# A change to a kernel

A Trainium2 kernel in raw Bass. Each change is traced through the code before it is run; then its result is given, and at the end why.

## The inputs

From the reference program:

~~~python
kernel_name = 'mk_decoder_postln_d1_seqx_r8_446e17'
~~~

The reference program's inputs, by name, type and shape:

~~~text
x: float32 [4, 256, 512]
ctx_4096: float32 [4, 1601, 512]
L0_attn_Wq: float32 [512, 512]
L0_attn_bq: float32 [512]
L0_attn_Wk: float32 [512, 512]
L0_attn_bk: float32 [512]
L0_attn_Wv: float32 [512, 512]
L0_attn_bv: float32 [512]
L0_attn_Wo: float32 [512, 512]
L0_attn_bo: float32 [512]
L0_xattn_Wq: float32 [512, 4096]
L0_xattn_bq: float32 [4096]
L0_xattn_Wkv: float32 [512, 2048]
L0_xattn_bkv: float32 [2048]
L0_xattn_Wo: float32 [4096, 512]
L0_xattn_bo: float32 [512]
L0_ffn_base_W: float32 [512, 512]
L0_ffn_gate_W: float32 [28, 512]
L0_ffn_lora_A: float32 [28, 8, 512]
L0_ffn_lora_B: float32 [28, 512, 8]
~~~

## The kernel

This version passes the check below. Parts that the changes do not touch are left out, as marked.

~~~python
from contextlib import ExitStack
import numpy as np
import concourse.bass as bass
from concourse import mybir
F32 = mybir.dt.float32
F32R = mybir.dt.float32r
BF16 = mybir.dt.bfloat16
U32 = mybir.dt.uint32
ALU = mybir.AluOpType
ACT = mybir.ActivationFunctionType
AX = mybir.AxisListType
P = 128
B, S, D = 4, 256, 512
DC = D // P
TB = S // P
NH, DH = 32, 16
HB = P // DH
NM = NH // HB
XH, XKV, XD = 32, 8, 128
G = XH // XKV
NP = XKV // 2
LK = 1601
KT = (LK + P - 1) // P
LAST = LK - (KT - 1) * P
LKP = LK + 1
NE, RANK = 28, 8
ER = NE * RANK
LORA_SCALING = 16 / 8
GA = NE + ER
EPS = 1e-5
NEG = -1.0e30
XSCALE = 1.0 / float(np.sqrt(XD))
SSCALE = 1.0 / float(np.sqrt(DH))
KCH = [(0, 400), (400, 400), (800, 400), (1200, 402)]
MCH = [((0, 400), (400, 400), 400), ((800, 402), (1200, 402), 401)]
PIECES = 4
CTX_PIECES = [(0, 400), (400, 800), (800, 1200), (1200, LK)]
WKV_AT = (3, 5, 7, 9)
JOBS = [("K", 0, j) for j in range(4)] + [("Q", 0, g) for g in range(G)] \
    + [("K", 1, j) for j in range(4)] + [("Q", 1, g) for g in range(G)] + [("V", 0, t) for t in range(KT)]
NJ = len(JOBS)
HALVES = 4
NT = HALVES * KT
QH = 2 * S
RING = 3
assert (NJ + NT) % RING == 0 and NT % 2 == 0
PAIRS = 8
MXU = HALVES * (PAIRS + 1) + 1
MAX_AT = (10, 12, 14, 16, 18, 20, 22, 24)
C_ID, C_HM, C_IOTA, C_EPS, C_BK, C_BV, C_BQ = 0, 128, 136, 164, 165, 173, 181
C_N = C_BQ + XH
def at(turn, per_turn, n):
    return turn * per_turn + (per_turn + n)
def build(nc, x, x_t, ctx_t, ws, wkv, wq, wo, bo_s, bo_x, wb, wga, wlb, rope, consts, bmask, out, nb=B):
    with ExitStack() as ctx:
        def sb(name, shape, dt=F32, stack=ctx):
            return stack.enter_context(nc.sbuf_tensor(name, shape, dt))
        def sem(name):
            return ctx.enter_context(nc.semaphore(name))
        cst = sb("cst", [P, C_N])
# ... lines 61 to 65 left out
        xres = sb("xres", [P, TB, D])
        xt = sb("xt", [P, DC, S])
# ... lines 68 to 72 left out
        stage = sb("stage", [P, DC * 512])
        wkvh = sb("wkvh", [P, DC, 512], F32R)
        wkvl = sb("wkvl", [P, DC, 512], F32R)
        ident = cst[:, C_ID:C_ID + P]
        with ExitStack() as st:
            wsb = sb("wsb", [P, 3077], stack=st)
            rp = sb("rp", [P, 2, S], stack=st)
            bos = sb("bos", [P, D], stack=st)
            qr = sb("qr", [P, S], stack=st)
            kr = sb("kr", [P, S], stack=st)
            t1 = sb("t1", [P, S], stack=st)
            t2 = sb("t2", [P, S], stack=st)
            qm = sb("qm", [P, 2, S], stack=st)
            vx = sb("vx", [P, TB, HB * (P + DH)], stack=st)
            pn = sb("pn", [P, 3, 384], stack=st)
            pt = sb("pt", [P, 2, 384], stack=st)
            nmx = sb("nmx", [P, 3, 2], stack=st)
            sm = sb("sm", [P, 3, 2], stack=st)
            rsm = sb("rsm", [P, 3, 2], stack=st)
            ots = sb("ots", [P, S], stack=st)
        with ExitStack() as st:
            wbt = sb("wbt", [P, DC, D], stack=st)
            wgat = sb("wgat", [P, DC, GA], stack=st)
            wlbt = sb("wlbt", [P, 2, D], stack=st)
            box = sb("box", [P, D], stack=st)
# ... lines 98 to 109 left out
            gate = sb("gate", [P, TB, NE], stack=st)
            hg = sb("hg", [P, TB, ER], stack=st)
            hgt = sb("hgt", [P, TB, 2, P], stack=st)
        kh = sb("kh", [P, 2, LKP], F32R)
        kl = sb("kl", [P, 2, LKP], F32R)
        vh = sb("vh", [P, KT, 256], F32R)
        vl = sb("vl", [P, KT, 256], F32R)
# ... lines 117 to 129 left out
        bank = [ctx.enter_context(nc.psum_tensor(f"bank{i}", [P, 512], F32)) for i in range(RING)]
        mx = ctx.enter_context(nc.psum_tensor("mx", [P, 2, 512], F32))
        pv = ctx.enter_context(nc.psum_tensor("pv", [P, 2, 512], F32))
        dn = ctx.enter_context(nc.psum_tensor("dn", [P, 512], F32))
        s_bank = [mx[:, 0, :], mx[:, 1, :], bank[2][:, :]]
        c_ld, c_set, phase, passed = (sem(n) for n in ("c_ld", "c_set", "phase", "passed"))
        x_ld, f_ld, stage_ld, split, stored = (sem(n) for n in ("x_ld", "f_ld", "stage_ld", "split", "stored"))
        split_hi, split_lo, xr_ok = sem("split_hi"), sem("split_lo"), sem("xr_ok")
        ln, ln_sd, xt_ps, xt_ok = (sem(n) for n in ("ln", "ln_sd", "xt_ps", "xt_ok"))
        f_mm, f_v, f_e, f_t, f_tc, f_o = (sem(n) for n in ("f_mm", "f_v", "f_e", "f_t", "f_tc", "f_o"))
        w_ld, s_qkv, s_rope, s_vz = (sem(n) for n in ("w_ld", "s_qkv", "s_rope", "s_vz"))
        s_qm, s_sc, s_mx, s_exp, s_rs, s_pn = (sem(n) for n in ("s_qm", "s_sc", "s_mx", "s_exp", "s_rs", "s_pn"))
        s_tp, s_ptc, s_pv, s_ot, s_y, s_res = (sem(n) for n in ("s_tp", "s_ptc", "s_pv", "s_ot", "s_y", "s_res"))
        wq_ld, wo_ld, wo_used = sem("wq_ld"), [sem("wo_ld0"), sem("wo_ld1")], sem("wo_used")
        job, job_hi, job_lo = sem("job"), sem("job_hi"), sem("job_lo")
        mx_mm, mx_free, m4_ok, mt_mm, shift_ok = (sem(n) for n in ("mx_mm", "mx_free", "m4_ok", "mt_mm", "shift_ok"))
        sc_mm, exp_ok, hi_ok, lo_ok, sum_ok, pv_mm = (sem(n) for n in ("sc_mm", "exp_ok", "hi_ok", "lo_ok", "sum_ok", "pv_mm"))
        den_mm, rden_ok, on_ok, ot_ok = (sem(n) for n in ("den_mm", "rden_ok", "on_ok", "ot_ok"))
        N_STAGE = 4 + NP
        N_CONST = 2 * 16
        N_ROPE = 8
        N_LN = 9
        N_FV = 7 + 4 + 2 * TB + 1 + TB
        def held(eng):
            eng.sem_inc(passed, 1)
        def all_meet(eng, b, k):
            held(eng)
            eng.drain().then_inc(phase, 1)
            eng.wait_ge(phase, b * 15 + 5 * (k + 1))
            held(eng)
        block = ctx.enter_context(nc.Block())
        @block.sync
        def _(sp):
            sp.dma_start(cst[:, :], consts).then_inc(c_ld, 16)
            sp.dma_start(blockm[:, :, :], bmask).then_inc(c_ld, 16)
            for s_, n in ((x_ld, 64), (f_ld, 64), (stage_ld, 16 * N_STAGE), (w_ld, 16), (wq_ld, 32),
                          (wo_ld[0], 32), (wo_ld[1], 32), (stored, 16)):
                sp.sem_inc(s_, n)
            sp.dma_start(stage[:, :], wkv[0]).then_inc(stage_ld, 16)
            with sp.Fori(0, nb) as b:
                sp.dma_start(xres[:, :, :], x[b]).then_inc(x_ld, 16)
                sp.dma_start(xt[:, :, :], x_t[b]).then_inc(x_ld, 16)
                sp.dma_start(rp[:, :, :], rope).then_inc(x_ld, 16)
                sp.dma_start(bos[:, :], bo_s).then_inc(x_ld, 16)
                with sp.Fori(0, NM) as m:
                    t = b * NM + m
                    sp.wait_ge(s_y, at(t, 2, 0))
                    held(sp)
                    sp.wait_ge(s_ot, at(t, 1, 0))
                    held(sp)
                    sp.wait_ge(s_rope, at(t, N_ROPE, 0))
                    sp.dma_start(wsb[:, :], ws[m]).then_inc(w_ld, 16)
                    sp.wait_ge(split, at(b, N_STAGE, 1) + m)
                    sp.dma_start(stage[:, 0:LK], ctx_t[b, m]).then_inc(stage_ld, 16)
                all_meet(sp, b, 0)
                with sp.Fori(0, NP) as p:
                    t = b * NP + p
                    for kv in range(2):
                        sp.wait_ge(job, at(t, NJ, 0) if kv == 0 else at(t, NJ, 8))
                        sp.dma_start(wqb[:, :, :], wq[2 * p + kv]).then_inc(wq_ld, 16)
                    sp.wait_ge(split, at(b, N_STAGE, 5) + p)
                    sp.dma_start(stage[:, :], wkv[p + 1]).then_inc(stage_ld, 16)
                    for c in range(4):
                        sp.wait_ge(wo_used, at(t, 4, c - 1))
                        sp.dma_start(wob[:, c % 2, :, :], wo[4 * p + c]).then_inc(wo_ld[c % 2], 16)
                all_meet(sp, b, 1)
                sp.dma_start(wbt[:, :, :], wb).then_inc(f_ld, 16)
                sp.dma_start(wgat[:, :, :], wga).then_inc(f_ld, 16)
                sp.dma_start(wlbt[:, :, :], wlb).then_inc(f_ld, 16)
                sp.dma_start(box[:, :], bo_x).then_inc(f_ld, 16)
                sp.wait_ge(ln, at(b, 3 * N_LN, 3 * N_LN))
                sp.dma_start(out[b], xres[:, :, :]).then_inc(stored, 16)
                sp.wait_ge(stored, at(b, 16, 16))
                all_meet(sp, b, 2)
        @block.gpsimd
        def _(pool):
            nc.gpsimd.memset(ones[:, :], 1.0).then_inc(c_set, 1)
            nc.gpsimd.memset(negones[:, :].bitcast(F32), -1.0).then_inc(c_set, 1)
            nc.gpsimd.memset(ctxh[:, :, LK:LKP].bitcast(F32), 0.0).then_inc(c_set, 1)
            nc.gpsimd.memset(ctxl[:, :, LK:LKP].bitcast(F32), 0.0).then_inc(c_set, 1)
            nc.gpsimd.memset(identb[:, :], 0.0).then_inc(c_set, 1)
            nc.gpsimd.memset(maskb[:, :], 0.0).then_inc(c_set, 1)
            pool.wait_ge(c_set, 6)
            nc.gpsimd.affine_select(out=identb[:, :], in_=identb[:, :], compare_op=ALU.not_equal, fill=1.0,
                                    base=0, pattern=[[-1, P]], channel_multiplier=1).then_inc(c_set, 1)
            nc.gpsimd.affine_select(out=maskb[:, :], in_=maskb[:, :], compare_op=ALU.is_ge, fill=NEG,
                                    base=0, pattern=[[-1, P]], channel_multiplier=1).then_inc(c_set, 1)
            pool.sem_inc(split, N_STAGE)
            pool.sem_inc(sum_ok, HALVES * (KT - 1))
            wstage = stage[:, :].rearrange("p (c n) -> p c n", c=DC)
            def low_part(k, lo, hi, src, n):
                pool.wait_ge(split_hi, n * PIECES + k + 1)
                part = nc.gpsimd.tensor_tensor(lo, src, hi, ALU.subtract)
                part.then_inc(split_lo, 1)
                if k == PIECES - 1:
                    pool.wait_ge(split_lo, (n + 1) * PIECES)
                    pool.sem_inc(split, 1)
            for k in range(PIECES):
                low_part(k, wkvl[:, k, :], wkvh[:, k, :], wstage[:, k, :], 0)
            with pool.Fori(0, nb) as b:
                with pool.Fori(0, DC) as c:
                    for k, (a, z) in enumerate(CTX_PIECES):
                        low_part(k, ctxl[:, c, a:z], ctxh[:, c, a:z], stage[:, a:z], b * N_STAGE + c + 1)
                all_meet(pool, b, 0)
                with pool.Fori(0, NP) as p:
                    t = b * NP + p
                    for h in range(HALVES):
                        acc = psm[:, h % 2, :]
                        pool.wait_ge(den_mm, at(t, HALVES, h - 1))
                        for i in range(1, KT):
                            n = LAST if i == KT - 1 else P
                            g = h * KT + i
                            pool.wait_ge(exp_ok, at(t, NT, g + 1))
                            if i == 1:
                                add = nc.gpsimd.tensor_tensor(acc, p32[:, (g - 1) % 2, :], p32[:, g % 2, :], ALU.add)
                            else:
                                pool.wait_ge(sum_ok, at(t, HALVES * (KT - 1), h * (KT - 1) + i - 1))
                                add = nc.gpsimd.tensor_tensor(acc[0:n], acc[0:n], p32[0:n, g % 2, :], ALU.add)
                            add.then_inc(sum_ok, 1)
                            if h == 1 and i in WKV_AT:
                                k = WKV_AT.index(i)
                                low_part(k, wkvl[:, k, :], wkvh[:, k, :], wstage[:, k, :], b * N_STAGE + 5 + p)
                all_meet(pool, b, 1)
                all_meet(pool, b, 2)
        def sums_after(g):
            h, i = divmod(g, KT)
            return h * (KT - 1) + max(i, 1)
        def add_bv(act, t, p, h):
            act.wait_ge(on_ok, at(t, HALVES, h + 1))
            held(act)
            nc.scalar.activation(ot[:, 2 * h:2 * h + 2, :], ot[:, 2 * h:2 * h + 2, :], ACT.Identity,
                                 bias=cst[:, bass.ds(2 * p + (C_BV + h // 2), 1)]).then_inc(ot_ok, 1)
        @block.scalar
        def _(act):
            for s_, n in ((ln_sd, 3), (xt_ok, 4), (f_e, 1), (f_tc, 4), (s_exp, 2 * HB), (s_ptc, HB), (s_ot, 1),
                          (job_hi, NJ), (exp_ok, NT), (hi_ok, NT), (ot_ok, HALVES)):
                act.sem_inc(s_, n)
            act.wait_ge(c_ld, N_CONST)
            def deviation(b, k):
                act.wait_ge(ln, at(b, 3 * N_LN, N_LN * k + 6))
                nc.scalar.activation(rstd[:, :], mv[:, :, 1], ACT.Sqrt, bias=cst[:, C_EPS:C_EPS + 1]).then_inc(ln_sd, 1)
            def copy_xt(b, k):
                for tb in range(TB):
                    act.wait_ge(xt_ps, at(b, 2 * TB, TB * k + tb + 1))
                    nc.scalar.activation(xt[:, :, tb * P:(tb + 1) * P],
                                         bank[tb][:, :].rearrange("p (c n) -> p c n", c=DC), ACT.Copy).then_inc(xt_ok, 1)
            def high_part(hi, src):
                nc.scalar.activation(hi, src, ACT.Copy).then_inc(split_hi, 1)
# ... lines 278 to 281 left out
            with act.Fori(0, nb) as b:
                with act.Fori(0, NM) as m:
                    t = b * NM + m
                    act.wait_ge(s_y, at(t, 2, 0))
                    for h in range(HB + 2):
                        if h < HB:
                            act.wait_ge(s_mx, at(t, 2 * HB, 2 * h + 2))
# ... lines 289 to 303 left out
                            a, z = CTX_PIECES[h // 2]
                            high_part(ctxh[:, bass.ds(m, 1), a:z], stage[:, a:z].unsqueeze(1))
                    act.wait_ge(s_pv, at(t, HB, HB))
                    nc.scalar.activation(ots[:, :], dn[:, 0:S], ACT.Identity, bias=wsb[:, 3076:3077]).then_inc(s_ot, 1)
                deviation(b, 0)
                copy_xt(b, 0)
                all_meet(act, b, 0)
                with act.Fori(0, NP) as p:
                    t = b * NP + p
                    for j, (kind, kv, i) in enumerate(JOBS):
# ... lines 314 to 348 left out
                        if i == KT - 1 and h >= 1:
                            add_bv(act, t, p, h - 1)
                    add_bv(act, t, p, HALVES - 1)
                all_meet(act, b, 1)
                deviation(b, 1)
                copy_xt(b, 1)
                act.wait_ge(f_v, at(b, N_FV, 7))
# ... lines 356 to 358 left out
                    for k, n in enumerate((P, ER - P)):
                        nc.scalar.activation(hgt[0:n, tb, k, :], pv[0:n, tb, k * P:(k + 1) * P], ACT.Copy).then_inc(f_tc, 1)
                deviation(b, 2)
                all_meet(act, b, 2)
        @block.vector
        def _(dve):
            for s_, n in ((ln, 3 * N_LN), (f_v, N_FV), (s_rope, N_ROPE), (s_qm, HB), (s_mx, 2 * HB), (s_rs, HB),
# ... lines 366 to 369 left out
            def layernorm(b, k, add):
                def done(n):
                    dve.wait_ge(ln, at(b, 3 * N_LN, N_LN * k + n))
                for tb in range(TB):
                    add(tb).then_inc(ln, 1)
                done(2)
                for tb in range(TB):
                    nc.vector.bn_stats(stats[:, tb, :], xres[:, tb, :]).then_inc(ln, 1)
                done(4)
                held(dve)
                for tb in range(TB):
                    nc.vector.bn_aggr(mv[:, tb, :], stats[:, tb, :]).then_inc(ln, 1)
                dve.wait_ge(ln_sd, at(b, 3, k + 1))
                nc.vector.reciprocal(rstd[:, :], rstd[:, :]).then_inc(ln, 1)
                done(7)
                for tb in range(TB):
                    nc.vector.tensor_scalar(xres[:, tb, :], xres[:, tb, :], mv[:, tb, 0:1], rstd[:, tb:tb + 1],
                                            ALU.subtract, ALU.mult).then_inc(ln, 1)
            with dve.Fori(0, nb) as b:
                nc.vector.memset(vx[:, :, :], 0.0).then_inc(s_vz, 1)
                dve.wait_ge(s_vz, b + 1)
                dve.wait_ge(x_ld, at(b, 64, 64))
                held(dve)
                with dve.Fori(0, NM) as m:
                    t = b * NM + m
                    dve.wait_ge(w_ld, at(t, 16, 16))
                    dve.wait_ge(s_qm, at(t, HB, 0))
                    for k, (dst, base) in enumerate(((qr, 0), (kr, 1))):
                        dve.wait_ge(s_qkv, at(t, 3, k + 1))
                        if k == 0:
                            dve.wait_ge(s_rope, at(t, N_ROPE, 0))
                        else:
                            dve.wait_ge(s_rope, at(t, N_ROPE, 3))
                            dve.wait_ge(s_sc, at(t, HB, 0))
                        for q, (tmp, c0) in enumerate(((t1, 0), (t2, S))):
                            nc.vector.scalar_tensor_tensor(tmp[:, :], bank[k][:, c0:c0 + S],
                                                           wsb[:, 3072 + 2 * k + q:3073 + 2 * k + q], rp[:, q, :],
                                                           ALU.add, ALU.mult).then_inc(s_rope, 1)
                        dve.wait_ge(s_rope, at(t, N_ROPE, 3 * k + 2))
                        nc.vector.tensor_tensor(dst[:, :], t1[:, :], t2[:, :], ALU.add).then_inc(s_rope, 1)
                    dve.wait_ge(s_qkv, at(t, 3, 3))
                    dve.wait_ge(s_pv, at(t, HB, 0))
                    for tb in range(TB):
                        nc.vector.tensor_copy(vx[:, tb, :].rearrange("p (h x) -> p h x", h=HB)[:, :, 0:DH],
# ... lines 414 to 436 left out
                            for qb, (a, z) in enumerate(((0, 128), (128, 384))):
                                nc.vector.tensor_scalar(pn[:, k % 3, a:z], pn[:, k % 3, a:z], rsm[:, k % 3, qb:qb + 1],
                                                        None, ALU.mult).then_inc(s_pn, 1)
                    for tb in range(TB):
                        dve.wait_ge(s_y, at(t, 2, tb + 1))
                        dve.wait_ge(s_res, at(t, 2, tb - 1))
                        nc.vector.tensor_tensor(xres[:, tb, :], xres[:, tb, :], bank[tb][:, :], ALU.add).then_inc(s_res, 1)
                dve.wait_ge(s_res, at(b * NM + (NM - 1), 2, 2))
                layernorm(b, 0, lambda tb: nc.vector.tensor_tensor(xres[:, tb, :], xres[:, tb, :], bos[:, :], ALU.add))
                all_meet(dve, b, 0)
                with dve.Fori(0, NP) as p:
                    t = b * NP + p
                    def reduce_pair(h, r):
# ... lines 450 to 527 left out
                        res.then_inc(xr_ok, 1)
                    dve.wait_ge(xr_ok, t * 2 + 2)
                    dve.sem_inc(mx_free, 1)
                all_meet(dve, b, 1)
                dve.wait_ge(f_ld, at(b, 64, 64))
                layernorm(b, 1, lambda tb: nc.vector.tensor_tensor(xres[:, tb, :], xres[:, tb, :], box[:, :], ALU.add))
                fv = [0]
                def step(ins):
                    ins.then_inc(f_v, 1)
                    fv[0] += 1
                def last():
                    dve.wait_ge(f_v, at(b, N_FV, fv[0]))
# ... lines 540 to 574 left out
                assert fv[0] == N_FV, fv
                dve.wait_ge(f_o, at(b, TB, TB))
                layernorm(b, 2, lambda tb: nc.vector.tensor_tensor(xres[:, tb, :], xres[:, tb, :], bank[tb][:, :], ALU.add))
                all_meet(dve, b, 2)
        @block.tensor
        def _(pe):
            for s_, n in ((xt_ps, 4), (f_mm, TB), (f_t, TB), (f_o, TB), (s_qkv, 3), (s_sc, HB), (s_tp, HB), (s_pv, HB),
                          (s_y, 2), (wo_used, 4), (job, NJ), (mx_mm, HALVES * PAIRS), (mt_mm, HALVES), (sc_mm, NT),
                          (pv_mm, NT), (den_mm, HALVES)):
                pe.sem_inc(s_, n)
            pe.wait_ge(c_ld, N_CONST)
            pe.wait_ge(c_set, 8)
            def mm(dst, lhs, rhs, first, final):
                return nc.tensor.matmul(dst, lhs, rhs, start=first, stop=final)
            def transpose_x(b, k):
                pe.wait_ge(ln, at(b, 3 * N_LN, N_LN * (k + 1)))
                for tb in range(TB):
                    for c in range(DC):
                        tr = nc.tensor.transpose(bank[tb][:, c * P:(c + 1) * P], xres[:, tb, c * P:(c + 1) * P], ident)
                    tr.then_inc(xt_ps, 1)
            with pe.Fori(0, nb) as b:
                pe.wait_ge(x_ld, at(b, 64, 64))
                held(pe)
                with pe.Fori(0, NM) as m:
                    t = b * NM + m
                    pe.wait_ge(w_ld, at(t, 16, 16))
                    pe.wait_ge(s_res, at(t, 2, 0))
                    pe.wait_ge(s_rope, at(t, N_ROPE, 0))
                    for kind in range(4):
                        dst = bank[kind // 2][:, (kind % 2) * S:(kind % 2 + 1) * S]
                        for c in range(DC):
                            last = mm(dst, wsb[:, kind * 512 + c * P:kind * 512 + (c + 1) * P], xt[:, c, :], c == 0, c == DC - 1)
                        if kind % 2:
                            last.then_inc(s_qkv, 1)
                    for tb in range(TB):
                        for c in range(DC):
                            last = mm(bank[2][:, tb * P:(tb + 1) * P], xt[:, c, tb * P:(tb + 1) * P],
                                      wsb[:, 4 * 512 + c * P:4 * 512 + (c + 1) * P], c == 0, c == DC - 1)
                    last.then_inc(s_qkv, 1)
                    pe.wait_ge(s_rope, at(t, N_ROPE, 6))
                    pe.wait_ge(s_ot, at(t, 1, 0))
                    for h in range(HB + 3):
                        if h < HB:
# ... lines 618 to 638 left out
                            mm(dn[:, 0:S], vx[:, 0, k * P:(k + 1) * P], pt[:, k % 2, 0:S], k == 0, False)
                            mm(dn[:, P:S], vx[:, 1, k * P:(k + 1) * P], pt[:, k % 2, S:S + P], False, k == HB - 1).then_inc(s_pv, 1)
                    pe.wait_ge(s_ot, at(t, 1, 1))
                    for tb in range(TB):
                        mm(bank[tb][:, :], ots[:, tb * P:(tb + 1) * P], wsb[:, 2560:3072], True, True).then_inc(s_y, 1)
                pe.wait_ge(s_res, at(b * NM + (NM - 1), 2, 2))
                transpose_x(b, 0)
                pe.wait_ge(split, at(b, N_STAGE, 5))
                pe.wait_ge(xt_ok, at(b, 4, 2))
                all_meet(pe, b, 0)
                with pe.Fori(0, NP) as p:
                    t = b * NP + p
                    pe.wait_ge(split, at(b, N_STAGE, 5) + p)
# ... lines 652 to 744 left out
                                last = mm(mx[:, tb, :], ot[:, 2 * c + k, tb * P:(tb + 1) * P], wob[:, c % 2, k, :],
                                          c == 0 and k == 0, c == 3 and k == 1)
                        last.then_inc(wo_used, 1)
                all_meet(pe, b, 1)
                transpose_x(b, 1)
                pe.wait_ge(f_ld, at(b, 64, 64))
                pe.wait_ge(xt_ok, at(b, 4, 4))
# ... lines 752 to 755 left out
                    last.then_inc(f_mm, 1)
                for tb in range(TB):
                    for c in range(DC):
                        mm(bank[tb][:, :], xt[:, c, tb * P:(tb + 1) * P], wbt[:, c, :], c == 0, False)
                pe.wait_ge(f_v, at(b, N_FV, N_FV))
                for tb in range(TB):
                    for k, n in enumerate((P, ER - P)):
# ... lines 763 to 765 left out
                    pe.wait_ge(f_tc, at(b, 4, 2 * tb + 2))
                    mm(bank[tb][:, :], hgt[:, tb, 0, :], wlbt[:, 0, :], False, False)
                    mm(bank[tb][:, :], hgt[0:ER - P, tb, 1, :], wlbt[0:ER - P, 1, :], False, True).then_inc(f_o, 1)
                all_meet(pe, b, 2)
_OUT = ((B, TB, P, D), "float32")
def kernel(**inputs):
    import concourse.bacc as bacc
# ... lines 773 to 775 left out
    args = {n: nc.dram_tensor(f"in_{n}", a.shape, mybir.dt.from_np(a.dtype), kind="ExternalInput").ap()
            for n, a in arrays.items()}
    o = nc.dram_tensor("out", (B, P, TB, D), F32, kind="ExternalOutput").ap()
    build(nc, **args, out=o)
    r = run_bass_kernel_spmd(nc, [{f"in_{n}": a for n, a in arrays.items()}], core_ids=[0])
    return np.ascontiguousarray(r.results[0]["out"].transpose(0, 2, 1, 3)).reshape(B, S, D)
def lay_out(i):
    c = np.ascontiguousarray
    swap = np.arange(D) ^ 1
    kinds = [(i["L0_attn_Wq"], i["L0_attn_bq"]), (i["L0_attn_Wq"][swap], i["L0_attn_bq"][swap]),
             (i["L0_attn_Wk"], i["L0_attn_bk"]), (i["L0_attn_Wk"][swap], i["L0_attn_bk"][swap]),
             (i["L0_attn_Wv"], i["L0_attn_bv"])]
    ws = np.zeros((NM, P, 3077), np.float32)
    for m in range(NM):
        rows = slice(m * P, (m + 1) * P)
        for k, (w, bias) in enumerate(kinds):
            ws[m, :, k * 512:(k + 1) * 512] = w[rows].T.reshape(DC, P, P).transpose(1, 0, 2).reshape(P, 512)
            ws[m, :, 3072 + k] = bias[rows]
        ws[m, :, 2560:3072] = i["L0_attn_Wo"].T[rows]
    w = i["L0_xattn_Wkv"].reshape(DC, P, 2, NP, 2 * XD).transpose(3, 1, 0, 2, 4).reshape(NP, P, DC * 4 * XD)
    wkv = c(np.concatenate([w, w[:1]]))
    wq = c(i["L0_xattn_Wq"].reshape(DC, P, XKV, G * XD).transpose(2, 1, 0, 3))
    wo = c(i["L0_xattn_Wo"].reshape(XH // 2, 2, P, D).transpose(0, 2, 1, 3))
    rows_b = lambda v: c(np.broadcast_to(v, (P, D)))
    wga = np.concatenate([i["L0_ffn_gate_W"], i["L0_ffn_lora_A"].reshape(ER, D)])
# ... lines 801 to 807 left out
    rope = np.stack([np.cos(ang).T[d // 2], np.sin(ang).T[d // 2] * sign[:, None]], axis=1).astype(np.float32)
    consts = np.zeros((P, C_N), np.float32)
    consts[:, C_ID:C_ID + P] = np.eye(P)
    consts[:, C_HM:C_HM + HB] = np.arange(P)[:, None] // DH == np.arange(HB)
    consts[:, C_IOTA:C_IOTA + NE] = np.arange(NE)
    consts[:, C_EPS] = EPS
    consts[:, C_BK:C_BK + XKV] = i["L0_xattn_bkv"][:XKV * XD].reshape(XKV, XD).T
    consts[:, C_BV:C_BV + XKV] = i["L0_xattn_bkv"][XKV * XD:].reshape(XKV, XD).T
    consts[:, C_BQ:C_BQ + XH] = i["L0_xattn_bq"].reshape(XH, XD).T
    bmask = c(np.broadcast_to(np.eye(4, dtype=np.float32)[:, :, None], (4, 4, P)))
    return dict(
        x=c(i["x"].reshape(B, TB, P, D).transpose(0, 2, 1, 3)),
        x_t=c(i["x"].reshape(B, S, DC, P).transpose(0, 3, 2, 1)),
        ctx_t=c(i["ctx_4096"].reshape(B, LK, DC, P).transpose(0, 2, 3, 1)),
        ws=ws, wkv=wkv, wq=wq, wo=wo, bo_s=rows_b(i["L0_attn_bo"]), bo_x=rows_b(i["L0_xattn_bo"]),
        wb=c(i["L0_ffn_base_W"].T.reshape(DC, P, D).transpose(1, 0, 2)),
        wga=c(wga.T.reshape(DC, P, GA).transpose(1, 0, 2)), wlb=c(wlb.transpose(1, 0, 2)),
        rope=rope, consts=consts, bmask=bmask)
~~~

## The check

Each version is built for the chip and then run in the instruction-level simulator with its race detector on. The run must end, and the outputs must be finite and agree with the reference within bounds. A version can fail by a data race, a semaphore race, a deadlock, NaN or inf, wrong values, a read of memory that it has not written, or a refusal by the build. The simulator fills memory that was never written with NaN and refuses most reads of bytes that still belong to an earlier tile. The race detector takes semaphore waits and drains, with what follows from them, as order. Queue order serves between TensorE's matmuls and transposes, except in the row-tile case below; on another engine it does not order a compute instruction's write after an earlier compute instruction's read, whatever the distance. It also counts as data races, when nothing orders them, two engines on one PSUM bank and 32-partition quadrant, reads included; two matmuls from different row tiles of one tiling mode into one bank and quadrant; and two Pool instructions in which different Q7 cores both read or both write the same 16 partitions, the cores being counted from each operand's start partition. A wait on an engine's compute instruction covers its earlier compute instructions. Most reads of SBUF or PSUM bytes last written under another tensor's name are refused, padding included.

## Change 1, to the kernel above

~~~diff
--- before.py
+++ after.py
@@ -47,8 +47,9 @@
 PAIRS = 8
 MXU = HALVES * (PAIRS + 1) + 1
 MAX_AT = (10, 12, 14, 16, 18, 20, 22, 24)
-C_ID, C_HM, C_IOTA, C_EPS, C_BK, C_BV, C_BQ = 0, 128, 136, 164, 165, 173, 181
-C_N = C_BQ + XH
+C_ID, C_HM, C_IOTA, C_EPS, C_BK, C_BV, C_BQ, C_SW = 0, 128, 136, 164, 165, 173, 181, 213
+C_N = C_SW + P
+W_QKV = 3 * D + 2
 def at(turn, per_turn, n):
     return turn * per_turn + (per_turn + n)
 def build(nc, x, x_t, ctx_t, ws, wkv, wq, wo, bo_s, bo_x, wb, wga, wlb, rope, consts, bmask, out, nb=B):
@@ -74,22 +75,7 @@
         wkvh = sb("wkvh", [P, DC, 512], F32R)
         wkvl = sb("wkvl", [P, DC, 512], F32R)
         ident = cst[:, C_ID:C_ID + P]
-        with ExitStack() as st:
-            wsb = sb("wsb", [P, 3077], stack=st)
-            rp = sb("rp", [P, 2, S], stack=st)
-            bos = sb("bos", [P, D], stack=st)
-            qr = sb("qr", [P, S], stack=st)
-            kr = sb("kr", [P, S], stack=st)
-            t1 = sb("t1", [P, S], stack=st)
-            t2 = sb("t2", [P, S], stack=st)
-            qm = sb("qm", [P, 2, S], stack=st)
-            vx = sb("vx", [P, TB, HB * (P + DH)], stack=st)
-            pn = sb("pn", [P, 3, 384], stack=st)
-            pt = sb("pt", [P, 2, 384], stack=st)
-            nmx = sb("nmx", [P, 3, 2], stack=st)
-            sm = sb("sm", [P, 3, 2], stack=st)
-            rsm = sb("rsm", [P, 3, 2], stack=st)
-            ots = sb("ots", [P, S], stack=st)
+        swap = cst[:, C_SW:C_SW + P]
         with ExitStack() as st:
             wbt = sb("wbt", [P, DC, D], stack=st)
             wgat = sb("wgat", [P, DC, GA], stack=st)
@@ -110,6 +96,23 @@
             gate = sb("gate", [P, TB, NE], stack=st)
             hg = sb("hg", [P, TB, ER], stack=st)
             hgt = sb("hgt", [P, TB, 2, P], stack=st)
+            wqkv = sb("wqkv", [P, W_QKV], stack=st)
+            wos = sb("wos", [P, D + 1], stack=st)
+            qkb = sb("qkb", [P, 2, S], stack=st)
+            rp = sb("rp", [P, 2, S], stack=st)
+            bos = sb("bos", [P, D], stack=st)
+            qr = sb("qr", [P, S], stack=st)
+            kr = sb("kr", [P, S], stack=st)
+            t1 = sb("t1", [P, S], stack=st)
+            t2 = sb("t2", [P, S], stack=st)
+            qm = sb("qm", [P, 2, S], stack=st)
+            vx = sb("vx", [P, TB, HB * (P + DH)], stack=st)
+            pn = sb("pn", [P, 3, 384], stack=st)
+            pt = sb("pt", [P, 2, 384], stack=st)
+            nmx = sb("nmx", [P, 3, 2], stack=st)
+            sm = sb("sm", [P, 3, 2], stack=st)
+            rsm = sb("rsm", [P, 3, 2], stack=st)
+            ots = sb("ots", [P, S], stack=st)
         kh = sb("kh", [P, 2, LKP], F32R)
         kl = sb("kl", [P, 2, LKP], F32R)
         vh = sb("vh", [P, KT, 256], F32R)
@@ -133,11 +136,11 @@
         dn = ctx.enter_context(nc.psum_tensor("dn", [P, 512], F32))
         s_bank = [mx[:, 0, :], mx[:, 1, :], bank[2][:, :]]
         c_ld, c_set, phase, passed = (sem(n) for n in ("c_ld", "c_set", "phase", "passed"))
-        x_ld, f_ld, stage_ld, split, stored = (sem(n) for n in ("x_ld", "f_ld", "stage_ld", "split", "stored"))
+        x_ld, xt_ld, rp_ld, f_ld, stage_ld, split, stored = (sem(n) for n in ("x_ld", "xt_ld", "rp_ld", "f_ld", "stage_ld", "split", "stored"))
         split_hi, split_lo, xr_ok = sem("split_hi"), sem("split_lo"), sem("xr_ok")
         ln, ln_sd, xt_ps, xt_ok = (sem(n) for n in ("ln", "ln_sd", "xt_ps", "xt_ok"))
-        f_mm, f_v, f_e, f_t, f_tc, f_o = (sem(n) for n in ("f_mm", "f_v", "f_e", "f_t", "f_tc", "f_o"))
-        w_ld, s_qkv, s_rope, s_vz = (sem(n) for n in ("w_ld", "s_qkv", "s_rope", "s_vz"))
+        f_mm, f_base, f_v, f_e, f_t, f_tc, f_o = (sem(n) for n in ("f_mm", "f_base", "f_v", "f_e", "f_t", "f_tc", "f_o"))
+        wq1_ld, wo1_ld, s_qkv, s_qkb, s_rope, s_vz = (sem(n) for n in ("wq1_ld", "wo1_ld", "s_qkv", "s_qkb", "s_rope", "s_vz"))
         s_qm, s_sc, s_mx, s_exp, s_rs, s_pn = (sem(n) for n in ("s_qm", "s_sc", "s_mx", "s_exp", "s_rs", "s_pn"))
         s_tp, s_ptc, s_pv, s_ot, s_y, s_res = (sem(n) for n in ("s_tp", "s_ptc", "s_pv", "s_ot", "s_y", "s_res"))
         wq_ld, wo_ld, wo_used = sem("wq_ld"), [sem("wo_ld0"), sem("wo_ld1")], sem("wo_used")
@@ -152,36 +155,41 @@
         N_FV = 7 + 4 + 2 * TB + 1 + TB
         def held(eng):
             eng.sem_inc(passed, 1)
-        def all_meet(eng, b, k):
-            held(eng)
-            eng.drain().then_inc(phase, 1)
-            eng.wait_ge(phase, b * 15 + 5 * (k + 1))
-            held(eng)
         block = ctx.enter_context(nc.Block())
         @block.sync
         def _(sp):
             sp.dma_start(cst[:, :], consts).then_inc(c_ld, 16)
             sp.dma_start(blockm[:, :, :], bmask).then_inc(c_ld, 16)
-            for s_, n in ((x_ld, 64), (f_ld, 64), (stage_ld, 16 * N_STAGE), (w_ld, 16), (wq_ld, 32),
-                          (wo_ld[0], 32), (wo_ld[1], 32), (stored, 16)):
+            for s_, n in ((x_ld, 32), (xt_ld, 16), (rp_ld, 16), (f_ld, 64), (stage_ld, 16 * N_STAGE),
+                          (wq1_ld, 16), (wo1_ld, 16), (wq_ld, 32), (wo_ld[0], 32), (wo_ld[1], 32), (stored, 16)):
                 sp.sem_inc(s_, n)
+            def first_weights():
+                sp.dma_start(wqkv[:, :], ws[0, :, 0:W_QKV]).then_inc(wq1_ld, 16)
+                sp.dma_start(rp[:, :, :], rope).then_inc(rp_ld, 16)
+                sp.dma_start(wos[:, :], ws[0, :, W_QKV:W_QKV + D + 1]).then_inc(wo1_ld, 16)
+                sp.dma_start(bos[:, :], bo_s).then_inc(x_ld, 16)
+            sp.dma_start(xt[:, :, :], x_t[0]).then_inc(xt_ld, 16)
+            first_weights()
+            sp.dma_start(xres[:, :, :], x[0]).then_inc(x_ld, 16)
             sp.dma_start(stage[:, :], wkv[0]).then_inc(stage_ld, 16)
             with sp.Fori(0, nb) as b:
-                sp.dma_start(xres[:, :, :], x[b]).then_inc(x_ld, 16)
-                sp.dma_start(xt[:, :, :], x_t[b]).then_inc(x_ld, 16)
-                sp.dma_start(rp[:, :, :], rope).then_inc(x_ld, 16)
-                sp.dma_start(bos[:, :], bo_s).then_inc(x_ld, 16)
-                with sp.Fori(0, NM) as m:
+                with sp.Fori(0, NM - 1) as m:
                     t = b * NM + m
-                    sp.wait_ge(s_y, at(t, 2, 0))
+                    sp.wait_ge(split, at(b, N_STAGE, 1) + m)
                     held(sp)
-                    sp.wait_ge(s_ot, at(t, 1, 0))
+                    sp.dma_start(stage[:, 0:LK], ctx_t[b, m]).then_inc(stage_ld, 16)
+                    sp.wait_ge(s_qkv, at(t, 5, 5))
                     held(sp)
-                    sp.wait_ge(s_rope, at(t, N_ROPE, 0))
-                    sp.dma_start(wsb[:, :], ws[m]).then_inc(w_ld, 16)
-                    sp.wait_ge(split, at(b, N_STAGE, 1) + m)
-                    sp.dma_start(stage[:, 0:LK], ctx_t[b, m]).then_inc(stage_ld, 16)
-                all_meet(sp, b, 0)
+                    sp.wait_ge(s_qkb, at(t, 2, 2))
+                    held(sp)
+                    sp.dma_start(wqkv[:, :], ws[m + 1, :, 0:W_QKV]).then_inc(wq1_ld, 16)
+                    sp.wait_ge(s_y, at(t, 2, 2))
+                    held(sp)
+                    sp.dma_start(wos[:, :], ws[m + 1, :, W_QKV:W_QKV + D + 1]).then_inc(wo1_ld, 16)
+                sp.wait_ge(split, at(b, N_STAGE, NM))
+                sp.dma_start(stage[:, 0:LK], ctx_t[b, NM - 1]).then_inc(stage_ld, 16)
+                sp.wait_ge(xt_ps, at(b, 4, 2))
+                held(sp)
                 with sp.Fori(0, NP) as p:
                     t = b * NP + p
                     for kv in range(2):
@@ -192,15 +200,24 @@
                     for c in range(4):
                         sp.wait_ge(wo_used, at(t, 4, c - 1))
                         sp.dma_start(wob[:, c % 2, :, :], wo[4 * p + c]).then_inc(wo_ld[c % 2], 16)
-                all_meet(sp, b, 1)
+                sp.wait_ge(sc_mm, at(b * NP + (NP - 1), NT, NT))
+                held(sp)
+                sp.dma_start(box[:, :], bo_x).then_inc(f_ld, 16)
+                sp.dma_start(wgat[:, :, :], wga).then_inc(f_ld, 16)
                 sp.dma_start(wbt[:, :, :], wb).then_inc(f_ld, 16)
-                sp.dma_start(wgat[:, :, :], wga).then_inc(f_ld, 16)
                 sp.dma_start(wlbt[:, :, :], wlb).then_inc(f_ld, 16)
-                sp.dma_start(box[:, :], bo_x).then_inc(f_ld, 16)
+                sp.wait_ge(wo_used, at(b * NP + (NP - 1), 4, 4))
+                held(sp)
+                first_weights()
+                sp.wait_ge(f_base, at(b, 1, 1))
+                held(sp)
+                sp.dma_start(xt[:, :, :], x_t[b + 1]).then_inc(xt_ld, 16)
                 sp.wait_ge(ln, at(b, 3 * N_LN, 3 * N_LN))
+                held(sp)
                 sp.dma_start(out[b], xres[:, :, :]).then_inc(stored, 16)
                 sp.wait_ge(stored, at(b, 16, 16))
-                all_meet(sp, b, 2)
+                held(sp)
+                sp.dma_start(xres[:, :, :], x[b + 1]).then_inc(x_ld, 16)
         @block.gpsimd
         def _(pool):
             nc.gpsimd.memset(ones[:, :], 1.0).then_inc(c_set, 1)
@@ -216,6 +233,7 @@
                                     base=0, pattern=[[-1, P]], channel_multiplier=1).then_inc(c_set, 1)
             pool.sem_inc(split, N_STAGE)
             pool.sem_inc(sum_ok, HALVES * (KT - 1))
+            nc.gpsimd.memset(vx[:, :, :], 0.0).then_inc(s_vz, 1)
             wstage = stage[:, :].rearrange("p (c n) -> p c n", c=DC)
             def low_part(k, lo, hi, src, n):
                 pool.wait_ge(split_hi, n * PIECES + k + 1)
@@ -230,7 +248,6 @@
                 with pool.Fori(0, DC) as c:
                     for k, (a, z) in enumerate(CTX_PIECES):
                         low_part(k, ctxl[:, c, a:z], ctxh[:, c, a:z], stage[:, a:z], b * N_STAGE + c + 1)
-                all_meet(pool, b, 0)
                 with pool.Fori(0, NP) as p:
                     t = b * NP + p
                     for h in range(HALVES):
@@ -249,8 +266,9 @@
                             if h == 1 and i in WKV_AT:
                                 k = WKV_AT.index(i)
                                 low_part(k, wkvl[:, k, :], wkvh[:, k, :], wstage[:, k, :], b * N_STAGE + 5 + p)
-                all_meet(pool, b, 1)
-                all_meet(pool, b, 2)
+                pool.wait_ge(wo_used, at(b * NP + (NP - 1), 4, 4))
+                held(pool)
+                nc.gpsimd.memset(vx[:, :, :], 0.0).then_inc(s_vz, 1)
         def sums_after(g):
             h, i = divmod(g, KT)
             return h * (KT - 1) + max(i, 1)
@@ -261,7 +279,7 @@
                                  bias=cst[:, bass.ds(2 * p + (C_BV + h // 2), 1)]).then_inc(ot_ok, 1)
         @block.scalar
         def _(act):
-            for s_, n in ((ln_sd, 3), (xt_ok, 4), (f_e, 1), (f_tc, 4), (s_exp, 2 * HB), (s_ptc, HB), (s_ot, 1),
+            for s_, n in ((ln_sd, 3), (xt_ok, 4), (f_e, 1), (f_tc, 4), (s_exp, 2 * HB), (s_ptc, HB), (s_ot, 1), (s_qkb, 2),
                           (job_hi, NJ), (exp_ok, NT), (hi_ok, NT), (ot_ok, HALVES)):
                 act.sem_inc(s_, n)
             act.wait_ge(c_ld, N_CONST)
@@ -282,6 +300,12 @@
             with act.Fori(0, nb) as b:
                 with act.Fori(0, NM) as m:
                     t = b * NM + m
+                    act.wait_ge(wq1_ld, at(t, 16, 16))
+                    for k in range(2):
+                        act.wait_ge(s_qkv, at(t, 5, k + 1))
+                        act.wait_ge(s_rope, at(t, N_ROPE, 3 * k - 2))
+                        nc.scalar.activation(qkb[:, k, :], bank[k][:, 0:S],
+                                             ACT.Identity, bias=wqkv[:, 3 * D + k:3 * D + k + 1]).then_inc(s_qkb, 1)
                     act.wait_ge(s_y, at(t, 2, 0))
                     for h in range(HB + 2):
                         if h < HB:
@@ -304,10 +328,10 @@
                             a, z = CTX_PIECES[h // 2]
                             high_part(ctxh[:, bass.ds(m, 1), a:z], stage[:, a:z].unsqueeze(1))
                     act.wait_ge(s_pv, at(t, HB, HB))
-                    nc.scalar.activation(ots[:, :], dn[:, 0:S], ACT.Identity, bias=wsb[:, 3076:3077]).then_inc(s_ot, 1)
+                    act.wait_ge(wo1_ld, at(t, 16, 16))
+                    nc.scalar.activation(ots[:, :], dn[:, 0:S], ACT.Identity, bias=wos[:, D:D + 1]).then_inc(s_ot, 1)
                 deviation(b, 0)
                 copy_xt(b, 0)
-                all_meet(act, b, 0)
                 with act.Fori(0, NP) as p:
                     t = b * NP + p
                     for j, (kind, kv, i) in enumerate(JOBS):
@@ -349,7 +373,6 @@
                         if i == KT - 1 and h >= 1:
                             add_bv(act, t, p, h - 1)
                     add_bv(act, t, p, HALVES - 1)
-                all_meet(act, b, 1)
                 deviation(b, 1)
                 copy_xt(b, 1)
                 act.wait_ge(f_v, at(b, N_FV, 7))
@@ -359,7 +382,6 @@
                     for k, n in enumerate((P, ER - P)):
                         nc.scalar.activation(hgt[0:n, tb, k, :], pv[0:n, tb, k * P:(k + 1) * P], ACT.Copy).then_inc(f_tc, 1)
                 deviation(b, 2)
-                all_meet(act, b, 2)
         @block.vector
         def _(dve):
             for s_, n in ((ln, 3 * N_LN), (f_v, N_FV), (s_rope, N_ROPE), (s_qm, HB), (s_mx, 2 * HB), (s_rs, HB),
@@ -386,28 +408,26 @@
                     nc.vector.tensor_scalar(xres[:, tb, :], xres[:, tb, :], mv[:, tb, 0:1], rstd[:, tb:tb + 1],
                                             ALU.subtract, ALU.mult).then_inc(ln, 1)
             with dve.Fori(0, nb) as b:
-                nc.vector.memset(vx[:, :, :], 0.0).then_inc(s_vz, 1)
                 dve.wait_ge(s_vz, b + 1)
-                dve.wait_ge(x_ld, at(b, 64, 64))
+                held(dve)
+                dve.wait_ge(rp_ld, at(b, 16, 16))
                 held(dve)
                 with dve.Fori(0, NM) as m:
                     t = b * NM + m
-                    dve.wait_ge(w_ld, at(t, 16, 16))
-                    dve.wait_ge(s_qm, at(t, HB, 0))
-                    for k, (dst, base) in enumerate(((qr, 0), (kr, 1))):
-                        dve.wait_ge(s_qkv, at(t, 3, k + 1))
+                    for k, dst in enumerate((qr, kr)):
                         if k == 0:
                             dve.wait_ge(s_rope, at(t, N_ROPE, 0))
+                            dve.wait_ge(s_qm, at(t, HB, 0))
                         else:
                             dve.wait_ge(s_rope, at(t, N_ROPE, 3))
                             dve.wait_ge(s_sc, at(t, HB, 0))
-                        for q, (tmp, c0) in enumerate(((t1, 0), (t2, S))):
-                            nc.vector.scalar_tensor_tensor(tmp[:, :], bank[k][:, c0:c0 + S],
-                                                           wsb[:, 3072 + 2 * k + q:3073 + 2 * k + q], rp[:, q, :],
-                                                           ALU.add, ALU.mult).then_inc(s_rope, 1)
+                        dve.wait_ge(s_qkb, at(t, 2, k + 1))
+                        nc.vector.tensor_tensor(t1[:, :], qkb[:, k, :], rp[:, 0, :], ALU.mult).then_inc(s_rope, 1)
+                        dve.wait_ge(s_qkv, at(t, 5, 4 + k))
+                        nc.vector.tensor_tensor(t2[:, :], bank[k][:, S:2 * S], rp[:, 1, :], ALU.mult).then_inc(s_rope, 1)
                         dve.wait_ge(s_rope, at(t, N_ROPE, 3 * k + 2))
                         nc.vector.tensor_tensor(dst[:, :], t1[:, :], t2[:, :], ALU.add).then_inc(s_rope, 1)
-                    dve.wait_ge(s_qkv, at(t, 3, 3))
+                    dve.wait_ge(s_qkv, at(t, 5, 3))
                     dve.wait_ge(s_pv, at(t, HB, 0))
                     for tb in range(TB):
                         nc.vector.tensor_copy(vx[:, tb, :].rearrange("p (h x) -> p h x", h=HB)[:, :, 0:DH],
@@ -437,13 +457,13 @@
                             for qb, (a, z) in enumerate(((0, 128), (128, 384))):
                                 nc.vector.tensor_scalar(pn[:, k % 3, a:z], pn[:, k % 3, a:z], rsm[:, k % 3, qb:qb + 1],
                                                         None, ALU.mult).then_inc(s_pn, 1)
+                    dve.wait_ge(x_ld, at(b, 32, 32))
                     for tb in range(TB):
                         dve.wait_ge(s_y, at(t, 2, tb + 1))
                         dve.wait_ge(s_res, at(t, 2, tb - 1))
                         nc.vector.tensor_tensor(xres[:, tb, :], xres[:, tb, :], bank[tb][:, :], ALU.add).then_inc(s_res, 1)
                 dve.wait_ge(s_res, at(b * NM + (NM - 1), 2, 2))
                 layernorm(b, 0, lambda tb: nc.vector.tensor_tensor(xres[:, tb, :], xres[:, tb, :], bos[:, :], ALU.add))
-                all_meet(dve, b, 0)
                 with dve.Fori(0, NP) as p:
                     t = b * NP + p
                     def reduce_pair(h, r):
@@ -528,7 +548,6 @@
                         res.then_inc(xr_ok, 1)
                     dve.wait_ge(xr_ok, t * 2 + 2)
                     dve.sem_inc(mx_free, 1)
-                all_meet(dve, b, 1)
                 dve.wait_ge(f_ld, at(b, 64, 64))
                 layernorm(b, 1, lambda tb: nc.vector.tensor_tensor(xres[:, tb, :], xres[:, tb, :], box[:, :], ALU.add))
                 fv = [0]
@@ -575,10 +594,9 @@
                 assert fv[0] == N_FV, fv
                 dve.wait_ge(f_o, at(b, TB, TB))
                 layernorm(b, 2, lambda tb: nc.vector.tensor_tensor(xres[:, tb, :], xres[:, tb, :], bank[tb][:, :], ALU.add))
-                all_meet(dve, b, 2)
         @block.tensor
         def _(pe):
-            for s_, n in ((xt_ps, 4), (f_mm, TB), (f_t, TB), (f_o, TB), (s_qkv, 3), (s_sc, HB), (s_tp, HB), (s_pv, HB),
+            for s_, n in ((xt_ps, 4), (f_mm, TB), (f_base, 1), (f_t, TB), (f_o, TB), (s_qkv, 5), (s_sc, HB), (s_tp, HB), (s_pv, HB),
                           (s_y, 2), (wo_used, 4), (job, NJ), (mx_mm, HALVES * PAIRS), (mt_mm, HALVES), (sc_mm, NT),
                           (pv_mm, NT), (den_mm, HALVES)):
                 pe.sem_inc(s_, n)
@@ -593,24 +611,28 @@
                         tr = nc.tensor.transpose(bank[tb][:, c * P:(c + 1) * P], xres[:, tb, c * P:(c + 1) * P], ident)
                     tr.then_inc(xt_ps, 1)
             with pe.Fori(0, nb) as b:
-                pe.wait_ge(x_ld, at(b, 64, 64))
+                pe.wait_ge(xt_ld, at(b, 16, 16))
+                held(pe)
+                pe.wait_ge(ln, at(b, 3 * N_LN, 2 - N_LN))
                 held(pe)
                 with pe.Fori(0, NM) as m:
                     t = b * NM + m
-                    pe.wait_ge(w_ld, at(t, 16, 16))
+                    pe.wait_ge(wq1_ld, at(t, 16, 16))
                     pe.wait_ge(s_res, at(t, 2, 0))
-                    pe.wait_ge(s_rope, at(t, N_ROPE, 0))
-                    for kind in range(4):
-                        dst = bank[kind // 2][:, (kind % 2) * S:(kind % 2 + 1) * S]
+                    pe.wait_ge(s_exp, at(t, 2 * HB, 0))
+                    for kind in range(2):
                         for c in range(DC):
-                            last = mm(dst, wsb[:, kind * 512 + c * P:kind * 512 + (c + 1) * P], xt[:, c, :], c == 0, c == DC - 1)
-                        if kind % 2:
-                            last.then_inc(s_qkv, 1)
+                            last = mm(bank[kind][:, 0:S], wqkv[:, kind * D + c * P:kind * D + (c + 1) * P], xt[:, c, :],
+                                      c == 0, c == DC - 1)
+                        last.then_inc(s_qkv, 1)
                     for tb in range(TB):
                         for c in range(DC):
                             last = mm(bank[2][:, tb * P:(tb + 1) * P], xt[:, c, tb * P:(tb + 1) * P],
-                                      wsb[:, 4 * 512 + c * P:4 * 512 + (c + 1) * P], c == 0, c == DC - 1)
+                                      wqkv[:, 2 * D + c * P:2 * D + (c + 1) * P], c == 0, c == DC - 1)
                     last.then_inc(s_qkv, 1)
+                    for kind in range(2):
+                        pe.wait_ge(s_qkb, at(t, 2, kind + 1))
+                        mm(bank[kind][:, S:2 * S], swap[:, :], qkb[:, kind, :], True, True).then_inc(s_qkv, 1)
                     pe.wait_ge(s_rope, at(t, N_ROPE, 6))
                     pe.wait_ge(s_ot, at(t, 1, 0))
                     for h in range(HB + 3):
@@ -639,13 +661,13 @@
                             mm(dn[:, 0:S], vx[:, 0, k * P:(k + 1) * P], pt[:, k % 2, 0:S], k == 0, False)
                             mm(dn[:, P:S], vx[:, 1, k * P:(k + 1) * P], pt[:, k % 2, S:S + P], False, k == HB - 1).then_inc(s_pv, 1)
                     pe.wait_ge(s_ot, at(t, 1, 1))
+                    pe.wait_ge(wo1_ld, at(t, 16, 16))
                     for tb in range(TB):
-                        mm(bank[tb][:, :], ots[:, tb * P:(tb + 1) * P], wsb[:, 2560:3072], True, True).then_inc(s_y, 1)
+                        mm(bank[tb][:, :], ots[:, tb * P:(tb + 1) * P], wos[:, 0:D], True, True).then_inc(s_y, 1)
                 pe.wait_ge(s_res, at(b * NM + (NM - 1), 2, 2))
                 transpose_x(b, 0)
                 pe.wait_ge(split, at(b, N_STAGE, 5))
                 pe.wait_ge(xt_ok, at(b, 4, 2))
-                all_meet(pe, b, 0)
                 with pe.Fori(0, NP) as p:
                     t = b * NP + p
                     pe.wait_ge(split, at(b, N_STAGE, 5) + p)
@@ -745,7 +767,6 @@
                                 last = mm(mx[:, tb, :], ot[:, 2 * c + k, tb * P:(tb + 1) * P], wob[:, c % 2, k, :],
                                           c == 0 and k == 0, c == 3 and k == 1)
                         last.then_inc(wo_used, 1)
-                all_meet(pe, b, 1)
                 transpose_x(b, 1)
                 pe.wait_ge(f_ld, at(b, 64, 64))
                 pe.wait_ge(xt_ok, at(b, 4, 4))
@@ -756,7 +777,8 @@
                     last.then_inc(f_mm, 1)
                 for tb in range(TB):
                     for c in range(DC):
-                        mm(bank[tb][:, :], xt[:, c, tb * P:(tb + 1) * P], wbt[:, c, :], c == 0, False)
+                        last = mm(bank[tb][:, :], xt[:, c, tb * P:(tb + 1) * P], wbt[:, c, :], c == 0, False)
+                last.then_inc(f_base, 1)
                 pe.wait_ge(f_v, at(b, N_FV, N_FV))
                 for tb in range(TB):
                     for k, n in enumerate((P, ER - P)):
@@ -766,7 +788,6 @@
                     pe.wait_ge(f_tc, at(b, 4, 2 * tb + 2))
                     mm(bank[tb][:, :], hgt[:, tb, 0, :], wlbt[:, 0, :], False, False)
                     mm(bank[tb][:, :], hgt[0:ER - P, tb, 1, :], wlbt[0:ER - P, 1, :], False, True).then_inc(f_o, 1)
-                all_meet(pe, b, 2)
 _OUT = ((B, TB, P, D), "float32")
 def kernel(**inputs):
     import concourse.bacc as bacc
@@ -781,17 +802,14 @@
     return np.ascontiguousarray(r.results[0]["out"].transpose(0, 2, 1, 3)).reshape(B, S, D)
 def lay_out(i):
     c = np.ascontiguousarray
-    swap = np.arange(D) ^ 1
-    kinds = [(i["L0_attn_Wq"], i["L0_attn_bq"]), (i["L0_attn_Wq"][swap], i["L0_attn_bq"][swap]),
-             (i["L0_attn_Wk"], i["L0_attn_bk"]), (i["L0_attn_Wk"][swap], i["L0_attn_bk"][swap]),
-             (i["L0_attn_Wv"], i["L0_attn_bv"])]
-    ws = np.zeros((NM, P, 3077), np.float32)
+    kinds = [(i["L0_attn_Wq"], i["L0_attn_bq"]), (i["L0_attn_Wk"], i["L0_attn_bk"]), (i["L0_attn_Wv"], i["L0_attn_bv"])]
+    ws = np.zeros((NM, P, W_QKV + D + 1), np.float32)
     for m in range(NM):
         rows = slice(m * P, (m + 1) * P)
         for k, (w, bias) in enumerate(kinds):
-            ws[m, :, k * 512:(k + 1) * 512] = w[rows].T.reshape(DC, P, P).transpose(1, 0, 2).reshape(P, 512)
-            ws[m, :, 3072 + k] = bias[rows]
-        ws[m, :, 2560:3072] = i["L0_attn_Wo"].T[rows]
+            ws[m, :, k * D:(k + 1) * D] = w[rows].T.reshape(DC, P, P).transpose(1, 0, 2).reshape(P, D)
+            ws[m, :, 3 * D + k if k < 2 else W_QKV + D] = bias[rows]
+        ws[m, :, W_QKV:W_QKV + D] = i["L0_attn_Wo"].T[rows]
     w = i["L0_xattn_Wkv"].reshape(DC, P, 2, NP, 2 * XD).transpose(3, 1, 0, 2, 4).reshape(NP, P, DC * 4 * XD)
     wkv = c(np.concatenate([w, w[:1]]))
     wq = c(i["L0_xattn_Wq"].reshape(DC, P, XKV, G * XD).transpose(2, 1, 0, 3))
@@ -808,6 +826,7 @@
     rope = np.stack([np.cos(ang).T[d // 2], np.sin(ang).T[d // 2] * sign[:, None]], axis=1).astype(np.float32)
     consts = np.zeros((P, C_N), np.float32)
     consts[:, C_ID:C_ID + P] = np.eye(P)
+    consts[:, C_SW:C_SW + P] = np.eye(P)[np.arange(P) ^ 1]
     consts[:, C_HM:C_HM + HB] = np.arange(P)[:, None] // DH == np.arange(HB)
     consts[:, C_IOTA:C_IOTA + NE] = np.arange(NE)
     consts[:, C_EPS] = EPS
@@ -815,9 +834,10 @@
     consts[:, C_BV:C_BV + XKV] = i["L0_xattn_bkv"][XKV * XD:].reshape(XKV, XD).T
     consts[:, C_BQ:C_BQ + XH] = i["L0_xattn_bq"].reshape(XH, XD).T
     bmask = c(np.broadcast_to(np.eye(4, dtype=np.float32)[:, :, None], (4, 4, P)))
+    again = lambda v: c(np.concatenate([v, v[:1]]))
     return dict(
-        x=c(i["x"].reshape(B, TB, P, D).transpose(0, 2, 1, 3)),
-        x_t=c(i["x"].reshape(B, S, DC, P).transpose(0, 3, 2, 1)),
+        x=again(i["x"].reshape(B, TB, P, D).transpose(0, 2, 1, 3)),
+        x_t=again(i["x"].reshape(B, S, DC, P).transpose(0, 3, 2, 1)),
         ctx_t=c(i["ctx_4096"].reshape(B, LK, DC, P).transpose(0, 2, 3, 1)),
         ws=ws, wkv=wkv, wq=wq, wo=wo, bo_s=rows_b(i["L0_attn_bo"]), bo_x=rows_b(i["L0_xattn_bo"]),
         wb=c(i["L0_ffn_base_W"].T.reshape(DC, P, D).transpose(1, 0, 2)),
~~~

### Trace

**Step 1, the hunks.**
- Constants: `C_SW` = 213, `C_N` = 341, `W_QKV` = 1538.
- SBUF: phase-1 tensors move into the feed-forward stack. `wsb` splits into `wqkv` and `wos`, `qkb` is new, and `kh` onward still reuses the space.
- Semaphores: `xt_ld`, `rp_ld`, `f_base`, `wq1_ld`, `wo1_ld`, `s_qkb` are added. `w_ld` goes. `s_qkv` is 5 a turn.
- All fifteen `all_meet` calls and the definition go.
- Sync: new prefetch order, `x[b + 1]`, `x_t[b + 1]`.
- Pool: zeroes `vx`, once before the loop and once per batch.
- Scalar: writes `qkb` from `bank[k]`; the `ots` bias comes from `wos`.
- Vector: rotary reads `qkb` and `bank[k][:, S:2S]`; the `x_ld` wait moves down.
- TensorE: two projections, V, two swap matmuls, `s_exp` wait, `ln` wait, `f_base`.
- Host: packed `ws`, swap matrix, `again`.

**Step 2, packing.** Columns 0:1536 hold Q, K, V; 1536 and 1537 hold the Q and K biases; 1538:2050 Wo; 2050 the V bias. `wqkv[:, 3 * D + k]`, `wos[:, 0:D]` and `wos[:, D:D + 1]` match, and the width 2051 is `W_QKV + D + 1`. The permutation `np.arange(P) ^ 1` is symmetric, so `lhsT.T @ rhs` swaps neighbours of the already biased Q, which equals the old swapped weights with swapped bias. Each 128-row block is closed under the swap. `again` gives x five entries, so `x[4]` at b=3 is in bounds. Lines 801 to 807 are left out; whether they use the host name `swap` cannot be seen.

**Step 3, the first turn (t=0).** Presets are s_qkv 5, s_qkb 2, s_rope 8. PE raises s_qkv to 6 (bank 0), 7 (bank 1), 8 (V, bank 2). ACT waits s_qkv ≥ 6 and s_rope ≥ 6, then writes `qkb[0]`: s_qkb 3. DVE's t1 waits s_qkb ≥ 3 and raises s_rope to 9. ACT's k=1 waits `at(0, 8, 1)` = 9, so it proceeds: s_qkb 4. PE's swap matmuls wait 3 and 4 and raise s_qkv to 9 and 10; DVE's t2 waits 9, then 10. No cycle. Rope steps remain 3 + 3, and PE still waits for 6; the two V copies' increments are in left-out lines, with `N_ROPE` unchanged.

**Step 4, does a bank collide in that turn?** ACT reads bank 0 while PE writes banks 1 and 2. The swap into bank 0 follows s_qkb, so ACT has finished there. DVE reads bank 0 after s_qkv 9 while PE may write bank 1, whose ACT read ended with s_qkb 4. The swap's start flag clears bits over a whole bank, but the Trainium skill's PSUM page says data stays, and no accumulation is open there. DVE's t2 has a single PSUM input. Legal and ordered.

**Step 5, next turn's overwrites.** PE waits `s_res` (banks 0, 1, and all earlier DVE work, the V copies included) and `s_exp` (ACT's reads of score banks, bank 2 among them). Thus dropping the `s_rope` wait loses nothing. `qkb[0]`'s old read is increment 1, and ACT waits for the previous turn's 6. `qkb[1]`'s old read is increment 4 of the previous turn, below 9 of this one. t1 and t2 are guarded by s_rope full, then 3; `qr` by `s_qm`, `kr` by `s_sc`.

**Step 6, the weight loads.** `wqkv` for m+1 follows `s_qkv` 5 and `s_qkb` 2: both PE's reads and ACT's bias reads. `wos` follows `s_y` 2, itself after `s_ot`, which covers ACT's bias read. One first load plus three in the loop gives four of 16 per batch, matching `at(t, 16, 16)`. Each next increment follows the consumers' waits, so no partial counts mix. `x_ld` gets bos and xres, 32 per batch; next batch's bos load follows `wo_used`, long after DVE's last `x_ld` wait.

**Step 7, Sync's progress.** At b=0, m=0 `split` ≥ 9 comes from preset 8 and the first wkv split. The ctx load is issued before Sync waits for `s_y`, so ACT's conversion in that turn can proceed. The waits run 9, 10, 11, then `at(0, 8, 4)` = 12. For b=1 the need is 17 = 8 + 1 + 4 + 4. After the last ctx, `xt_ps` needs nothing more from Sync. In the tail, wo pieces are issued before `wo_used` 4, and f_ld before `f_base`. No deadlock.

**Step 8, can phase 2 overwrite phase 1 without the barrier?** `kh` and its neighbours lie over all these tensors. PE starts jobs only after `transpose_x(b, 0)`, which waits `ln` for the whole layernorm, hence DVE's phase 1 and its bos reads. ACT's `ots` was consumed for `s_y`. Sync's wqb and wob loads wait `xt_ps`. Writers triggered by `job` inherit that order; PE also waits `xt_ok` 2 before banks 0 and 1 are reused.

**Step 9, phase 2 into phase 3.** By bytes, wbt 0–8192, wgat to 12224, wlbt to 16320, box to 18368; `kh` and `kl` end at 25648. So the early f_ld loads, issued after `sc_mm` is full, cover only `kh` and `kl`, whose last readers are score matmuls on PE; a wait on an engine's compute instruction covers its earlier compute instructions. The compute tensors behind box may reach `vh`, but DVE and ACT write them after `xr_ok`, after the output matmuls.

**Step 10, early phase-1 loads during phase 3.** Could `first_weights` hit live bytes? Phase-3 and phase-1 tensors are now disjoint, being in one stack. Against phase 2, `wo_used` 4 follows `ot_ok`, the value matmuls, and the denominator matmuls that consumed Pool's sums. The memset of `vx` on Pool waits likewise, and DVE awaits `s_vz` b+1. Residual code in lines 450 to 527 is partly unseen; its shown result uses `mx`.

**Step 11, xt, xres and banks at the batch turn.** `f_base` = b+2 is on PE's last read of xt. xres is reloaded only after `stored`. PE enters batch b+1 at `ln` ≥ `27b + 20`, exactly the two adds of layernorm 2 that read banks 0 and 1; b=0 passes on preset 27. ACT's copies from pv ended with `f_tc`. DVE's new xres add waits `x_ld`.

**Step 12, same-engine order and space.** Across layernorms `done(2)` and `done(4)` cover earlier stats and mv reads without the drains. Phase 1 plus phase 3 is about 61 KB plus lines 98 to 109; phase 2 has 52 KB in four tensors plus unseen ones. No total can be formed, but growth looks contained.

**Step 13, weighing.** No fault was found in the printed lines. The riskiest new access is the `first_weights` load over phase-2 bytes while phase 3 runs; `sp.wait_ge(wo_used, at(b * NP + (NP - 1), 4, 4))` closes it. What remains is unseen scratch use behind the removed barriers, with a data race as the likeliest failure. The forecast is a pass.

Verdict before the run: it passes the check (chance of passing: 80 in 100).

### Result

The version failed with a semaphore race.

~~~text
SemaphoreRace: The program ends on core 0 but no engine of the core is ordered after these semaphore increments. Wait for each on core 0 before the program ends (a plain Pool drain also waits for Pool's own DMAs):
  semaphore $104 x_ld: SP (I-284) (incremented it to 192)
~~~

## Trying a fix

The message says that the program ends with no engine ordered after instruction I-284 on SP, which raises `x_ld` to 192. The count is the preset 32, 32 for the first `bos` and `xres` loads, then 32 in each of four batches: 192, reached by `x[b + 1]` at b=3. Vector's highest wait is `at(3, 32, 32)` = 160. The new prefetch set this off, as no fifth batch consumes it. The last `x_t[b + 1]` and `first_weights()` loads also have no consumer; they are issued before the `out` store whose `stored` wait follows, which is likely why they are not listed. The repair tried here waits for the final counts. Sync, after its loop, is the place: all loads are issued there, and no prefetch is delayed.

~~~diff
--- before.py
+++ after.py
@@ -219,4 +219,8 @@
                 held(sp)
                 sp.dma_start(xres[:, :, :], x[b + 1]).then_inc(x_ld, 16)
+            for s_, n in ((xt_ld, at(nb, 16, 16)), (rp_ld, at(nb, 16, 16)), (wq1_ld, at(nb * NM, 16, 16)),
+                          (wo1_ld, at(nb * NM, 16, 16)), (x_ld, at(nb, 32, 32))):
+                sp.wait_ge(s_, n)
+                held(sp)
         @block.gpsimd
         def _(pool):
~~~

With `nb` = 4 the final waits are 96 for `xt_ld` and `rp_ld`, 288 for `wq1_ld` and `wo1_ld`, and 192 for `x_ld`. Each equals the preset plus every issued load, so none can hang, and the last prefetch is complete before the end. No memory is added. The remaining risk is wrong values; a pass is more likely. Chance of passing: 86 in 100.

The patched version passed the check.

The pass confirms that `x_ld` lacked a wait for its last increment; the patched version was not run on a chip. The patch cures this: Sync ends only when the final loads have landed. It gives up only that early end, since no prefetch moves. The waits on the other four semaphores and the `held(sp)` calls were not tested alone, nor was the likely reason for their silence. A wait after Vector's loop would also serve for `x_ld`.

## Why change 1 failed

The deciding rule is the message's: some engine must be ordered after every load's increment before the program ends. Before the change the loads stood at the head of each batch, and Vector and TensorE waited for `at(b, 64, 64)` in that batch, the last one included.

The loaded data is never used, so the output is not harmed. Whether a DMA still writing at the end harms a chip is not settled here.

The trace in hindsight. Steps 2, 6 and 11 touched the line without asking who waits for the last load. Step 2 left it at "`x[4]` at b=3 is in bounds". Step 6 said "`x_ld` gets bos and xres, 32 per batch", leaving out that the priming loads make five sets for four batches. Step 11 said "xres is reloaded only after `stored`", which settles the overwrite but not the completion. It was assumed that an unused prefetch needs nothing after it.

Step 11 also misnumbers TensorE's wait on `ln`: 27b + 20 is the wait on entering batch b, and on entering batch b+1 it is 27b + 47. This has no part in the failure.

The printed code gave the answer, by comparing the total of `x_ld` with its largest wait. For `xt_ld` the total of 96 also exceeds TensorE's last wait of 80, yet the message does not name it, so the comparison finds suspects and does not by itself prove the fault. Step 6's "four of 16 per batch" for the weights also hides a seventeenth load. Step 13 ranked unseen scratch use first, where the fault stood in printed lines.

To carry over. When loads move from the head of a loop to a prefetch at its end, compare each load semaphore's final total with the largest wait on it. Where the total is larger, as when the last trip's prefetch has no consumer, look for something else ordered after the last increment. This checker requires some engine to be ordered after it before the program ends.
